# A change to a kernel

A Trainium2 kernel in raw Bass. Each change is traced through the code before it is run; then its result is given, and at the end why.

## The inputs

From the reference program:

~~~python
kernel_name = 'mk_metaformer_d1_conv_nchw96_r4_876c02'
~~~

The reference program's inputs, by name, type and shape:

~~~text
x: float32 [8, 24, 64, 64]
L0_ffn_W1: float32 [96, 24]
L0_ffn_b1: float32 [96]
L0_ffn_W2: float32 [24, 96]
L0_ffn_b2: float32 [24]
~~~

## The kernel

This version passes the check below.

~~~python
import math
from contextlib import ExitStack
from types import SimpleNamespace
import concourse.bass as bass
from concourse import mybir
ALU = mybir.AluOpType
AX_X = mybir.AxisListType.X
AX_XY = mybir.AxisListType.XY
I32 = mybir.dt.int32
ACT = mybir.ActivationFunctionType
F32 = mybir.dt.float32
F16 = mybir.dt.float16
E5M2 = mybir.dt.float8e5
U16 = mybir.dt.uint16
BF16 = mybir.dt.bfloat16
P = 128
B, C, H, W = 8, 24, 64, 64
HIDDEN = 4 * C
HALVES = 2
PIX = B * H * W // P // HALVES
GROUPS = 4
GPIX = PIX // GROUPS
Q = 4
J = GPIX // Q
JP = J // 2
CQ = C * Q
TILES = Q * HIDDEN // P
NG = HALVES * GROUPS
UNITS = 4
UG = NG // UNITS
UPIX = PIX * HALVES // UNITS
SLABS = 2
CB = 2
CS = C // SLABS
QUAD = 32
QUADS = P // QUAD
S_MIN, S_MAX, ALPHA = 1, 5, 5.0
BASE_CUT = [0.5 + math.log(k / (8 - k)) / ALPHA for k in (1, 3, 5, 7)]
ADJ_CUT = [0.5 - math.log(3) / ALPHA, 0.5 + math.log(3) / ALPHA]
NEWTON = 4
EPS_MAG = 1e-6
EPS_V = 1e-6
FLAT = 8e-7
EPS_LN_C = 1e-6
EPS_LN_T = 1e-5
NY = 3
NH = 2
NZ = 2
WARM = 10
ADD_ON_VECTOR = [6, 7]
ADD_ON_POOL = [n for n in range(NG) if n not in ADD_ON_VECTOR]
def metaformer_block(nc, x, consts, w1, b1, w2, b2, out):
    with ExitStack() as ctx:
        def sb(name, shape, dt):
            return ctx.enter_context(nc.sbuf_tensor(name, shape, dt))
        def pb(name, shape, dt):
            return ctx.enter_context(nc.psum_tensor(name, shape, dt))
        def sem(name):
            return ctx.enter_context(nc.semaphore(name))
        X = sb("X", [P, NG, C, GPIX], F32)
        D = sb("D", [P, NG, C, GPIX], F32)
        F = sb("F", [P, NG, C, GPIX], F32)
        SQ = sb("SQ", [P, SLABS, UG, CS * GPIX], F32)
        CST = sb("CST", [P, consts.shape[1]], F32)
        ident = CST[:, 0:P]
        v_flat = CST[:, P:P + PIX]
        mask1 = CST[0:CQ, P + PIX:P + PIX + Q]
        mask2 = CST[:, P + PIX + Q:P + PIX + Q + TILES * Q]
        w1f = sb("w1f", [CQ, HIDDEN], F32)
        w2f = sb("w2f", [P, TILES, C], F32)
        b1f = sb("b1f", [P, TILES], F32)
        b2f = sb("b2f", [P, CQ], F32)
        w1q = sb("w1q", [CQ, Q, HIDDEN], E5M2)
        w2q = sb("w2q", [P, TILES, C, Q], E5M2)
        b1e = sb("b1e", [P, TILES], E5M2)
        b2e = sb("b2e", [P, CQ], E5M2)
        b1q = sb("b1q", [P, TILES], F32)
        b2q = sb("b2q", [P, CQ], F16)
        identq = sb("identq", [P, P], BF16)
        warm = sb("warm", [P, 512], BF16)
        eps0 = sb("eps0", [P, 1], F32)
        epsc = sb("epsc", [P, 1], F32)
        epst = sb("epst", [P, 1], F32)
        fac = sb("fac", [P, HALVES, PIX], F32)
        vinv = sb("vinv", [P, PIX], F32)
        xg = sb("xg", [P, HALVES, PIX], F32)
        quad = sb("quad", [P, QUAD], F32)
        peak = sb("peak", [QUAD, P], F32)
        peak1 = sb("peak1", [QUAD, 1], F32)
        uneven = sb("uneven", [QUAD, 1], I32)
        quad_t = sb("quad_t", [P, QUAD], F32)
        quad_r = sb("quad_r", [P, 1], F32)
        spread = sb("spread", [P, QUAD], F32)
        turned = sb("turned", [P, PIX], F32)
        pad_a = sb("pad_a", [P, 2, W + 2], F32)
        pad_b = sb("pad_b", [P, 2, W + 2], F32)
        flat_a = sb("flat_a", [P, 2, W], F32)
        flat_b = sb("flat_b", [P, 2, W], F32)
        root = sb("root", [P, 2, W], F32)
        rng = sb("rng", [P, 1], F32)
        rinv = sb("rinv", [P, 1], F32)
        quarter = sb("quarter", [P, 4], F32)
        base = sb("base", [P, 4], F32)
        stride = sb("stride", [P, W, 8], F32)
        hit = sb("hit", [P, W, 8], F32)
        left = sb("left", [P, 1, 8], F32)
        m = sb("m", [P, UNITS, UPIX], F32)
        xsum = sb("xsum", [P, UNITS, UPIX], F32)
        res = sb("res", [P, UNITS, UPIX], F32)
        var = sb("var", [P, UNITS, UPIX], F32)
        std = sb("std", [P, UNITS, UPIX], F32)
        r = sb("r", [P, UNITS, UPIX], F32)
        a = sb("a", [P, UNITS, UPIX], F32)
        k = sb("k", [P, UNITS, UPIX], F32)
        k2 = sb("k2", [P, UNITS, UPIX], F32)
        std2 = sb("std2", [P, UNITS, UPIX], F32)
        g = sb("g", [P, UNITS, UPIX], F32)
        XQ = sb("XQ", [P, 2, JP, CQ, 2], E5M2)
        XT = sb("XT", [CQ, 2, JP * P], BF16)
        Y16 = sb("Y16", [P, NY, J * P], F16)
        H16 = sb("H16", [P, NH, J * P], F16)
        HQ = sb("HQ", [P, 2, TILES, J * P], U16)
        Z1 = sb("Z1", [P, 2, J, CQ], F16)
        Z2 = sb("Z2", [P, NZ, J, CQ], F16)
        pH = pb("pH", [P, 2, J * P], F32)
        pT = pb("pT", [P, JP * P], BF16)
        pY = pb("pY", [P, 2, 512], F32)
        pS = pb("pS", [P, 2, UG, CB, GPIX], F32)
        s_x = [[sem(f"s_x{u}{i}") for i in range(SLABS)] for u in range(UNITS)]
        s_cst = sem("s_cst")
        s_w = sem("s_w")
        s_idq = sem("s_idq")
        s_wq = sem("s_wq")
        s_warm = sem("s_warm")
        s_eps = sem("s_eps")
        s_sum = sem("s_sum")
        s_mean = sem("s_mean")
        s_d = sem("s_d")
        s_sq = sem("s_sq")
        s_ssq = sem("s_ssq")
        s_var = sem("s_var")
        s_std = sem("s_std")
        s_flag = sem("s_flag")
        s_link = sem("s_link")
        s_again = sem("s_again")
        s_gen = [sem(f"s_gen{h}") for h in range(HALVES)]
        def pass_semaphores(i):
            return SimpleNamespace(
                a=sem(f"s_a{i}"), v2=sem(f"s_v2{i}"), std2=sem(f"s_std2{i}"), g=sem(f"s_g{i}"),
                ad=sem(f"s_ad{i}"), xad=[sem(f"s_xad{i}{n}") for n in range(NG)],
                xq=sem(f"s_xq{i}"), t=sem(f"s_t{i}"), xt=sem(f"s_xt{i}"), h=sem(f"s_h{i}"),
                y16=sem(f"s_y16{i}"), h16=sem(f"s_h16{i}"), hq=sem(f"s_hq{i}"),
                y=sem(f"s_y{i}"), z1=sem(f"s_z1{i}"), z2=sem(f"s_z2{i}"),
                res=sem(f"s_res{i}"), resv=sem(f"s_resv{i}"), out=sem(f"s_out{i}"))
        flat_pass, uneven_pass = pass_semaphores(0), pass_semaphores(1)
        def is_uneven(eng):
            eng.wait_ge(s_flag, 1)
            return eng.value_load(uneven[0:1, :]) != 0
        def result_ready(eng, s, n):
            if n in ADD_ON_VECTOR:
                eng.wait_ge(s.resv, ADD_ON_VECTOR.index(n) + 1)
            else:
                eng.wait_ge(s.res, ADD_ON_POOL.index(n) + 1)
        block = ctx.enter_context(nc.Block())
        @block.sync
        def _(sp):
            def store(s):
                for n in range(NG):
                    result_ready(sp, s, n)
                    sp.dma_start(out[n], F[:, n]).then_inc(s.out, 16)
            sp.dma_start(CST[:, 0:P], consts[:, 0:P]).then_inc(s_cst, 16)
            for u in range(UNITS):
                for i in range(SLABS):
                    sp.dma_start(X[:, u * UG:(u + 1) * UG, i * CS:(i + 1) * CS, :],
                                 x[u * UG:(u + 1) * UG, :, i * CS:(i + 1) * CS, :].rearrange("n p c s -> p n (c s)")
                                 ).then_inc(s_x[u][i], 16)
            store(flat_pass)
            uneven_map = is_uneven(sp)
            sp.wait_ge(flat_pass.out, 16 * NG)
            with sp.If(uneven_map):
                store(uneven_pass)
                sp.wait_ge(uneven_pass.out, 16 * NG)
        @block.gpsimd
        def _(pool):
            def add_conv(s, n):
                if n % UG == 0:
                    pool.wait_ge(s.a, n // UG + 1)
                pool.wait_ge(s_d, SLABS * (n // UG + 1))
                au = a[:, n // UG].rearrange("p (g s) -> p g s", g=UG)[:, n % UG, None, :].broadcast_to([P, C, GPIX])
                nc.gpsimd.tensor_tensor(F[:, n], D[:, n], au, ALU.mult).then_inc(s.ad, 1)
                pool.wait_ge(s.ad, n + 1)
                pool.dma_start(F[:, n], X[:, n], accum_op=ALU.add).then_inc(s.xad[n], 16)
            def add_ffn(s, n):
                pool.wait_ge(s.xad[n], 16)
                pool.wait_ge(s.z2, n + 1)
                fv = F[:, n].rearrange("p c (q j) -> p (c q) j", j=J)
                nc.gpsimd.tensor_tensor(fv, fv, Z2[:, n % NZ].rearrange("p j k -> p k j"), ALU.add).then_inc(s.res, 1)
            def residual(s):
                for n in range(NG + 1):
                    if n < NG:
                        add_conv(s, n)
                    if n >= 1 and n - 1 in ADD_ON_POOL:
                        add_ffn(s, n - 1)
            nc.gpsimd.memset(eps0[:], 1.0).then_inc(s_eps, 1)
            nc.gpsimd.memset(epsc[:], EPS_LN_C).then_inc(s_eps, 1)
            nc.gpsimd.memset(epst[:], EPS_LN_T).then_inc(s_eps, 1)
            residual(flat_pass)
            uneven_map = is_uneven(pool)
            with pool.If(uneven_map):
                pool.wait_ge(flat_pass.out, 16 * NG)
                residual(uneven_pass)
        @block.scalar
        def _(act):
            def square(u, i):
                act.wait_ge(s_d, u * SLABS + i + 1)
                if u >= 1:
                    act.wait_ge(s_ssq, u)
                nc.scalar.activation(SQ[:, i], D[:, u * UG:(u + 1) * UG, i * CS:(i + 1) * CS, :]
                                     .rearrange("p g c s -> p g (c s)"), ACT.Square).then_inc(s_sq, 1)
            def root(u):
                act.wait_ge(s_var, u + 1)
                nc.scalar.activation(std[:, u], var[:, u], ACT.Sqrt, bias=epsc[:], scale=1.0 / C).then_inc(s_std, 1)
            def root2(s, u):
                act.wait_ge(s.v2, u + 1)
                nc.scalar.activation(std2[:, u], k2[:, u], ACT.Sqrt, bias=epst[:], scale=1.0 / C).then_inc(s.std2, 1)
            def first_layer_out(s, u):
                act.wait_ge(s.h, u + 1)
                if u >= NY:
                    act.wait_ge(s.h16, u - NY + 1)
                nc.scalar.activation(Y16[:, u % NY], pH[:, u % 2], ACT.Copy).then_inc(s.y16, 1)
            def second_layer_out(s, n):
                act.wait_ge(s.y, n + 1)
                if n >= 2:
                    act.wait_ge(s.z2, n - 1)
                nc.scalar.activation(Z1[:, n % 2].rearrange("p (a j) k -> p a (j k)", a=2),
                                     pY[:, :, 0:J // 2 * CQ], ACT.Copy).then_inc(s.z1, 1)
            def groups(s, first):
                if first:
                    for i in range(SLABS):
                        square(0, i)
                    root(0)
                root2(s, 0)
                for n in range(NG):
                    u = n // UG
                    for t in range(TILES):
                        if u + 1 < UNITS and n % UG == 1 and t == 0 and first:
                            root(u + 1)
                        first_layer_out(s, n * TILES + t)
                        if u + 1 < UNITS and n % UG == 1 and t == 0:
                            root2(s, u + 1)
                        if t == 0 and n >= 1:
                            second_layer_out(s, n - 1)
                        if u + 1 < UNITS:
                            if first and n % UG == 0 and t >= 1:
                                square(u + 1, t - 1)
                second_layer_out(s, NG - 1)
            act.dma_start(w1f[:], w1).then_inc(s_w, 16)
            act.dma_start(w2f[:], w2).then_inc(s_w, 16)
            act.dma_start(b1f[:], b1).then_inc(s_w, 16)
            act.dma_start(b2f[:], b2).then_inc(s_w, 16)
            act.dma_start(CST[:, P:], consts[:, P:]).then_inc(s_w, 16)
            act.wait_ge(s_eps, 3)
            nc.scalar.activation(eps0[:], eps0[:], ACT.Sqrt)
            groups(flat_pass, True)
            uneven_map = is_uneven(act)
            with act.If(uneven_map):
                groups(uneven_pass, False)
        @block.tensor
        def _(pe):
            def channel_sum(u, i):
                pe.wait_ge(s_x[u][i], 16)
                if u >= 1:
                    pe.wait_ge(s_var, u)
                for c in range(i * CS, (i + 1) * CS, CB):
                    last = nc.tensor.matmul(pS[:, 0], ident, X[:, u * UG:(u + 1) * UG, c:c + CB, :],
                                            start=(c == 0), stop=(c == C - CB))
                if i == SLABS - 1:
                    last.then_inc(s_sum, 1)
            def square_sum(u, i):
                pe.wait_ge(s_sq, u * SLABS + i + 1)
                if i == 0:
                    pe.wait_ge(s_mean, u + 1)
                for c in range(0, CS, CB):
                    last = nc.tensor.matmul(pS[:, 1], ident, SQ[:, i, :, c * GPIX:(c + CB) * GPIX],
                                            start=(i == 0 and c == 0), stop=(i == SLABS - 1 and c == CS - CB))
                if i == SLABS - 1:
                    last.then_inc(s_ssq, 1)
            def transpose_group(s, n):
                pe.wait_ge(s.xq, n + 1)
                if n >= 1:
                    pe.wait_ge(s.xt, n)
                for j in range(JP):
                    last = nc.tensor.transpose(pT[0:CQ, j * P:(j + 1) * P],
                                               XQ[:, n % 2, j].rearrange("p k b -> p (k b)").bitcast(BF16), identq[:])
                last.then_inc(s.t, 1)
            def first_layer(s, n, t):
                u = n * TILES + t
                if t == 0:
                    pe.wait_ge(s.xt, n + 1)
                if u >= 2:
                    pe.wait_ge(s.y16, u - 1)
                for b in range(2):
                    last = nc.tensor.matmul(pH[:, u % 2, b * 512:(b + 1) * 512],
                                            w1q[:].rearrange("k q n -> k (q n)")[:, t * P:(t + 1) * P],
                                            XT[:, n % 2].bitcast(E5M2)[:, b::2],
                                            start=True, stop=True)
                last.then_inc(s.h, 1)
            def second_layer(s, n):
                pe.wait_ge(s.hq, (n + 1) * TILES)
                if n >= 1:
                    pe.wait_ge(s.z1, n)
                for j in range(J):
                    for t in range(TILES):
                        last = nc.tensor.matmul(pY[:, j // (J // 2), j % (J // 2) * CQ:(j % (J // 2) + 1) * CQ],
                                                HQ[:, n % 2, t, j * P:(j + 1) * P].bitcast(E5M2)[:, 0::2],
                                                w2q[:, t].rearrange("p c q -> p (c q)"),
                                                start=(t == 0), stop=(t == TILES - 1))
                last.then_inc(s.y, 1)
            def groups(s, first):
                if first:
                    for i in range(SLABS):
                        channel_sum(0, i)
                    for i in range(SLABS):
                        square_sum(0, i)
                    pe.wait_ge(s_idq, 1)
                    pe.wait_ge(s_wq, 1)
                    for i in range(SLABS):
                        channel_sum(1, i)
                transpose_group(s, 0)
                for t in range(TILES):
                    first_layer(s, 0, t)
                for n in range(NG):
                    u = n // UG
                    if n + 1 < NG:
                        transpose_group(s, n + 1)
                        first_layer(s, n + 1, 0)
                        first_layer(s, n + 1, 1)
                    second_layer(s, n)
                    if first and n % UG == 0 and u + 1 < UNITS:
                        for i in range(SLABS):
                            square_sum(u + 1, i)
                    if n + 1 < NG:
                        first_layer(s, n + 1, 2)
                    if first and n % UG == 1 and u + 2 < UNITS:
                        for i in range(SLABS):
                            channel_sum(u + 2, i)
            pe.wait_ge(s_warm, 1)
            for i in range(WARM):
                nc.tensor.matmul(pY[:, i % 2], warm[:, 0:P], warm[:], start=True, stop=True)
            pe.wait_ge(s_cst, 16)
            groups(flat_pass, True)
            uneven_map = is_uneven(pe)
            with pe.If(uneven_map):
                groups(uneven_pass, False)
        @block.vector
        def _(dve):
            count = [0]
            def link(ins):
                count[0] += 1
                ins.then_inc(s_link, 1)
                dve.wait_ge(s_link, count[0])
            def mean(u):
                dve.wait_ge(s_sum, u + 1)
                nc.vector.tensor_reduce(xsum[:, u], pS[:, 0].rearrange("p g c s -> p g s c"),
                                        AX_X, ALU.add).then_inc(s_mean, 1)
                dve.wait_ge(s_mean, u + 1)
                link(nc.vector.tensor_scalar(m[:, u], xsum[:, u], 1.0 / C, None, ALU.mult))
            def centre(u, i):
                mb = m[:, u].rearrange("p (g s) -> p g s", g=UG)[:, :, None, :].broadcast_to([P, UG, CS, GPIX])
                nc.vector.tensor_tensor(D[:, u * UG:(u + 1) * UG, i * CS:(i + 1) * CS, :],
                                        X[:, u * UG:(u + 1) * UG, i * CS:(i + 1) * CS, :],
                                        mb, ALU.subtract).then_inc(s_d, 1)
            def unevenness(u):
                xu = xg[:, u // 2, u % 2 * UPIX:(u % 2 + 1) * UPIX]
                link(nc.vector.scalar_tensor_tensor(res[:, u], m[:, u], -float(C), xsum[:, u], ALU.mult, ALU.add))
                link(nc.vector.tensor_tensor(xu, res[:, u], r[:, u], ALU.mult))
                link(nc.vector.tensor_reduce(quad[:, u:u + 1], xu, AX_X, ALU.max, apply_absolute_value=True))
            def flag():
                for q in range(QUADS):
                    last = nc.vector.transpose(peak[:, q * QUAD:(q + 1) * QUAD], quad[q * QUAD:(q + 1) * QUAD, :])
                link(last)
                link(nc.vector.tensor_reduce(peak1[:], peak[:], AX_X, ALU.max))
                link(nc.vector.memset(peak[:], 0.0))
                link(nc.vector.tensor_copy(peak[:, 0:1], peak1[:]))
                link(nc.vector.transpose(peak[:, QUAD:2 * QUAD], peak[:, 0:QUAD]))
                link(nc.vector.tensor_reduce(peak1[:], peak[:, QUAD:2 * QUAD], AX_X, ALU.max))
                nc.vector.tensor_scalar(uneven[0:1, :], peak1[0:1, :], C * FLAT, None, ALU.is_gt).then_inc(s_flag, 1)
            def image_spread(step, op):
                step(nc.vector.transpose(quad_t[:], quad[:]))
                step(nc.vector.tensor_reduce(quad_r[:], quad_t[:], AX_X, op))
                step(nc.vector.tensor_copy(quad_t[:], quad_r[:].broadcast_to([P, QUAD])))
                step(nc.vector.transpose(spread[:], quad_t[:]))
            def to_columns(step, out, rows):
                step(nc.vector.transpose(turned[:], rows))
                step(nc.vector.tensor_copy(out.rearrange("p k (i r) -> p r k i", r=2),
                                           turned[:].rearrange("p (r k i) -> p r k i", r=2, k=2)))
            def to_rows(step, out, columns):
                step(nc.vector.tensor_copy(turned[:].rearrange("p (r k i) -> p r k i", r=2, k=2),
                                           columns.rearrange("p k (i r) -> p r k i", r=2)))
                step(nc.vector.transpose(out, turned[:]))
            def visit_factor(step, h, v):
                step(nc.vector.tensor_scalar(vinv[:], v, EPS_V, None, ALU.add))
                step(nc.vector.reciprocal(vinv[:], vinv[:]))
                step(nc.vector.tensor_tensor(fac[:, h], v, vinv[:], ALU.mult))
            def uneven_visits(h):
                done = [0]
                def step(ins):
                    done[0] += 1
                    ins.then_inc(s_gen[h], 1)
                    dve.wait_ge(s_gen[h], done[0])
                tt, ts, stt = nc.vector.tensor_tensor, nc.vector.tensor_scalar, nc.vector.scalar_tensor_tensor
                for buf in (pad_a, pad_b):
                    step(nc.vector.memset(buf[:], 0.0))
                step(ts(pad_a[:, :, 1:W + 1], xg[:, h].rearrange("p (r w) -> p r w", r=2), 1.0 / C, None, ALU.mult))
                step(tt(flat_a[:], pad_a[:, :, 0:W], pad_a[:, :, 2:W + 2], ALU.subtract))
                step(stt(flat_b[:], pad_a[:, :, 1:W + 1], 2.0, pad_a[:, :, 0:W], ALU.mult, ALU.add))
                step(tt(flat_b[:], flat_b[:], pad_a[:, :, 2:W + 2], ALU.add))
                to_columns(step, pad_a[:, :, 1:H + 1], flat_a[:].rearrange("p r w -> p (r w)"))
                to_columns(step, pad_b[:, :, 1:H + 1], flat_b[:].rearrange("p r w -> p (r w)"))
                step(nc.vector.memset(pad_a[:, :, 0:1], 0.0))
                step(stt(flat_a[:], pad_a[:, :, 1:H + 1], 2.0, pad_a[:, :, 0:H], ALU.mult, ALU.add))
                step(tt(flat_a[:], flat_a[:], pad_a[:, :, 2:H + 2], ALU.add))
                step(tt(flat_b[:], pad_b[:, :, 0:H], pad_b[:, :, 2:H + 2], ALU.subtract))
                step(tt(flat_a[:], flat_a[:], flat_a[:], ALU.mult))
                step(tt(flat_b[:], flat_b[:], flat_b[:], ALU.mult))
                step(tt(flat_a[:], flat_a[:], flat_b[:], ALU.add))
                step(ts(flat_a[:], flat_a[:], EPS_MAG, None, ALU.add))
                step(nc.vector.tensor_single_scalar(root[:].bitcast(I32), flat_a[:].bitcast(I32), 1,
                                                    ALU.logical_shift_right))
                step(ts(root[:].bitcast(I32), root[:].bitcast(I32), float(0x1FBD1E00), None, ALU.add))
                for _ in range(NEWTON):
                    step(nc.vector.reciprocal(flat_b[:], root[:]))
                    step(tt(flat_b[:], flat_b[:], flat_a[:], ALU.mult))
                    step(tt(root[:], root[:], flat_b[:], ALU.add))
                    step(ts(root[:], root[:], 0.5, None, ALU.mult))
                step(nc.vector.tensor_reduce(quad[:, 0:1], root[:], AX_XY, ALU.max))
                step(nc.vector.tensor_reduce(quad[:, 1:2], root[:], AX_XY, ALU.min))
                step(ts(quad[:, 1:2], quad[:, 1:2], -1.0, None, ALU.mult))
                image_spread(step, ALU.max)
                step(tt(rng[:], spread[:, 0:1], spread[:, 1:2], ALU.add))
                step(ts(rinv[:], rng[:], EPS_MAG, None, ALU.add))
                step(nc.vector.reciprocal(rinv[:], rinv[:]))
                step(ts(rng[:], rng[:], 0.0, None, ALU.is_gt))
                step(tt(rinv[:], rinv[:], rng[:], ALU.mult))
                step(nc.vector.memset(pad_a[:], 0.0))
                step(ts(pad_a[:, :, 1:H + 1], root[:], spread[:, 1:2], rinv[:], ALU.add, ALU.mult))
                step(nc.vector.tensor_reduce(quad[:, 0:4].rearrange("p (k l) -> p k l", k=2),
                                             pad_a[:, :, 1:H + 1].rearrange("p k (l i) -> p k l i", l=2),
                                             AX_X, ALU.add))
                image_spread(step, ALU.add)
                step(nc.vector.memset(quad[:], 0.0))
                step(ts(quarter[:].rearrange("p (l k) -> p l k", l=2), spread[:, 0:4].rearrange("p (k l) -> p l k", k=2),
                        4.0 / (H * W), None, ALU.mult))
                step(ts(base[:], quarter[:], BASE_CUT[0], 1.0, ALU.is_lt, ALU.add))
                for cut, op in zip(BASE_CUT[1:], (ALU.is_le, ALU.is_lt, ALU.is_le)):
                    step(stt(base[:], quarter[:], cut, base[:], op, ALU.add))
                step(tt(flat_a[:], pad_a[:, :, 0:H], pad_a[:, :, 1:H + 1], ALU.add))
                step(tt(flat_a[:], flat_a[:], pad_a[:, :, 2:H + 2], ALU.add))
                step(nc.vector.memset(pad_b[:], 0.0))
                to_rows(step, flat_b[:].rearrange("p r w -> p (r w)"), flat_a[:])
                step(nc.vector.tensor_copy(pad_b[:, :, 1:W + 1], flat_b[:]))
                step(tt(flat_a[:], pad_b[:, :, 0:W], pad_b[:, :, 1:W + 1], ALU.add))
                step(tt(flat_a[:], flat_a[:], pad_b[:, :, 2:W + 2], ALU.add))
                step(ts(flat_a[:], flat_a[:], 1.0 / 9.0, None, ALU.mult))
                step(ts(flat_b[:], flat_a[:], ADJ_CUT[0], -1.0, ALU.is_lt, ALU.mult))
                step(stt(flat_b[:], flat_a[:], ADJ_CUT[1], flat_b[:], ALU.is_gt, ALU.add))
                to_columns(step, flat_a[:], flat_b[:].rearrange("p r w -> p (r w)"))
                for d, adj in enumerate((flat_b, flat_b, flat_a, flat_a)):
                    walk = stride[:, :, 2 * d:2 * d + 2].rearrange("p l k -> p k l")
                    if d % 2:
                        walk = walk[:, :, ::-1]
                    step(ts(walk, adj[:], base[:, d:d + 1], float(S_MIN), ALU.add, ALU.max))
                step(ts(stride[:], stride[:], float(S_MAX), None, ALU.min))
                step(nc.vector.memset(left[:], 0.0))
                at = done[0]
                with dve.Fori(0, W) as pos:
                    dve.wait_ge(s_gen[h], 2 * pos + at)
                    stt(hit[:, bass.ds(pos, 1), :], left[:], 0.0, stride[:, bass.ds(pos, 1), :],
                        ALU.is_equal, ALU.mult).then_inc(s_gen[h], 1)
                    dve.wait_ge(s_gen[h], 2 * pos + at + 1)
                    stt(left[:], left[:], -1.0, hit[:, bass.ds(pos, 1), :], ALU.add, ALU.add).then_inc(s_gen[h], 1)
                done[0] += 2 * W
                dve.wait_ge(s_gen[h], done[0])
                step(ts(hit[:], hit[:], 0.0, None, ALU.is_gt))
                way = [hit[:, :, 2 * d:2 * d + 2].rearrange("p l k -> p k l") for d in range(4)]
                step(tt(flat_a[:], way[2], way[3][:, :, ::-1], ALU.add))
                to_rows(step, flat_b[:].rearrange("p r w -> p (r w)"), flat_a[:])
                step(tt(flat_b[:], flat_b[:], way[0], ALU.add))
                step(tt(flat_b[:], flat_b[:], way[1][:, :, ::-1], ALU.add))
                visit_factor(step, h, flat_b[:].rearrange("p r w -> p (r w)"))
            def inverse_std(u):
                dve.wait_ge(s_ssq, u + 1)
                nc.vector.tensor_reduce(var[:, u], pS[:, 1].rearrange("p g c s -> p g s c"),
                                        AX_X, ALU.add).then_inc(s_var, 1)
                dve.wait_ge(s_std, u + 1)
                link(nc.vector.reciprocal(r[:, u], std[:, u]))
            def factors(s, chain, u):
                fu = fac[:, u // 2, u % 2 * UPIX:(u % 2 + 1) * UPIX]
                nc.vector.tensor_tensor(a[:, u], fu, r[:, u], ALU.mult).then_inc(s.a, 1)
                dve.wait_ge(s.a, u + 1)
                chain(nc.vector.tensor_scalar(k[:, u], a[:, u], 1.0, None, ALU.add))
                chain(nc.vector.tensor_tensor(k2[:, u], k[:, u], k[:, u], ALU.mult))
                nc.vector.tensor_tensor(k2[:, u], k2[:, u], var[:, u], ALU.mult).then_inc(s.v2, 1)
            def factors2(s, chain, u):
                dve.wait_ge(s.std2, u + 1)
                chain(nc.vector.reciprocal(std2[:, u], std2[:, u]))
                nc.vector.tensor_tensor(g[:, u], k[:, u], std2[:, u], ALU.mult).then_inc(s.g, 1)
                dve.wait_ge(s.g, u + 1)
            def quantize(s, n):
                u, i = divmod(n, UG)
                if n >= 2:
                    dve.wait_ge(s.t, n - 1)
                dv = D[:, n].rearrange("p c (k j) -> p c k j", j=JP)
                gv = g[:, u, i * GPIX:(i + 1) * GPIX].rearrange("p (k j) -> p k j", j=JP)[:, None].broadcast_to([P, C, 2 * Q, JP])
                ov = XQ[:, n % 2].rearrange("p j (c q) b -> p c (q b) j", q=Q)
                nc.vector.tensor_tensor(ov, dv, gv, ALU.mult, saturate=False).then_inc(s.xq, 1)
            def transposed_out(s, n):
                dve.wait_ge(s.t, n + 1)
                if n >= 2:
                    dve.wait_ge(s.h, (n - 1) * TILES)
                nc.vector.tensor_copy(XT[:, n % 2], pT[0:CQ]).then_inc(s.xt, 1)
            def bias_relu(s, u):
                dve.wait_ge(s.y16, u + 1)
                if u >= NH:
                    dve.wait_ge(s.hq, u - NH + 1)
                nc.vector.tensor_scalar(H16[:, u % NH], Y16[:, u % NY], b1q[:, u % TILES:u % TILES + 1], 0.0,
                                        ALU.add, ALU.max).then_inc(s.h16, 1)
            def quantize_hidden(s, u):
                n, t = divmod(u, TILES)
                dve.wait_ge(s.h16, u + 1)
                if n >= 2:
                    dve.wait_ge(s.y, n - 1)
                nc.vector.tensor_scalar(HQ[:, n % 2, t], H16[:, u % NH].bitcast(U16), 1.0 / 256, None,
                                        ALU.mult).then_inc(s.hq, 1)
            def second_bias(s, n):
                dve.wait_ge(s.z1, n + 1)
                if n >= NZ:
                    result_ready(dve, s, n - NZ)
                nc.vector.tensor_tensor(Z2[:, n % NZ], Z1[:, n % 2], b2q[:, None, :].broadcast_to([P, J, CQ]),
                                        ALU.add).then_inc(s.z2, 1)
                if n in ADD_ON_VECTOR:
                    dve.wait_ge(s.z2, n + 1)
                    dve.wait_ge(s.xad[n], 16)
                    fv = F[:, n].rearrange("p c (q j) -> p (c q) j", j=J)
                    nc.vector.tensor_tensor(fv, fv, Z2[:, n % NZ].rearrange("p j k -> p k j"),
                                            ALU.add).then_inc(s.resv, 1)
            def groups(s, chain, first):
                if first:
                    inverse_std(0)
                factors(s, chain, 0)
                factors2(s, chain, 0)
                quantize(s, 0)
                quantize(s, 1)
                transposed_out(s, 0)
                if first:
                    unevenness(0)
                    mean(1)
                for n in range(NG):
                    u = n // UG
                    stats = u + 1 < UNITS
                    for t in range(TILES):
                        if first and stats and n % UG == 0 and t < SLABS:
                            centre(u + 1, t)
                        if stats and n % UG == 1 and t == 0:
                            if first:
                                inverse_std(u + 1)
                            factors(s, chain, u + 1)
                        bias_relu(s, n * TILES + t)
                        quantize_hidden(s, n * TILES + t)
                        if t == 0:
                            if stats and n % UG == 1:
                                factors2(s, chain, u + 1)
                                quantize(s, n + 1)
                            if n + 1 < NG:
                                transposed_out(s, n + 1)
                            if n >= 1:
                                second_bias(s, n - 1)
                        if t == 1 and n % UG == 1 and stats:
                            quantize(s, n + 2)
                    if first and n % UG == 1 and stats:
                        unevenness(u + 1)
                        if u + 2 < UNITS:
                            mean(u + 2)
                    if first and n == NG - 2:
                        flag()
                second_bias(s, NG - 1)
            nc.vector.memset(warm[:], 0.0).then_inc(s_warm, 1)
            dve.wait_ge(s_cst, 16)
            nc.vector.tensor_copy(identq[:], ident).then_inc(s_idq, 1)
            link(nc.vector.memset(quad[:], 0.0))
            mean(0)
            for i in range(SLABS):
                centre(0, i)
            dve.wait_ge(s_w, 80)
            for h in range(HALVES):
                visit_factor(link, h, v_flat)
            link(nc.vector.tensor_copy(b1e[:], b1f[:], saturate=False))
            link(nc.vector.tensor_copy(b2e[:], b2f[:], saturate=False))
            link(nc.vector.tensor_copy(b1q[:], b1e[:]))
            link(nc.vector.tensor_copy(b2q[:], b2e[:]))
            nc.vector.tensor_tensor(w1q[:], w1f[:, None, :].broadcast_to([CQ, Q, HIDDEN]),
                                    mask1[:, :, None].broadcast_to([CQ, Q, HIDDEN]), ALU.mult, saturate=False)
            for t in range(TILES):
                last = nc.vector.tensor_tensor(w2q[:, t], w2f[:, t, :, None].broadcast_to([P, C, Q]),
                                               mask2[:, None, t * Q:(t + 1) * Q].broadcast_to([P, C, Q]), ALU.mult,
                                               saturate=False)
            last.then_inc(s_wq, 1)
            groups(flat_pass, link, True)
            uneven_map = is_uneven(dve)
            with dve.If(uneven_map):
                dve.wait_ge(flat_pass.ad, NG)
                for n in range(NG):
                    result_ready(dve, flat_pass, n)
                for h in range(HALVES):
                    uneven_visits(h)
                again = [0]
                def chain(ins):
                    again[0] += 1
                    ins.then_inc(s_again, 1)
                    dve.wait_ge(s_again, again[0])
                groups(uneven_pass, chain, False)
def constants():
    import numpy as np
    ident = np.eye(P, dtype=np.float32)
    i = np.arange(H)
    hits = (i % 4 == 0).astype(np.float32) + ((H - 1 - i) % 4 == 0)
    v = hits[:, None] + hits[None, :]
    v = np.tile(v.reshape(32, PIX), (4, 1))
    mask1 = np.zeros((P, Q), np.float32)
    mask1[:CQ] = np.arange(CQ)[:, None] % Q == np.arange(Q)
    rows = np.arange(TILES)[None, :] * P + np.arange(P)[:, None]
    mask2 = (rows[:, :, None] // HIDDEN == np.arange(Q)).reshape(P, TILES * Q)
    return np.concatenate([ident, v, mask1, mask2], axis=1).astype(np.float32)
def kernel(x, L0_ffn_W1, L0_ffn_b1, L0_ffn_W2, L0_ffn_b2):
    import numpy as np
    import concourse.bacc as bacc
    from concourse.bass_utils import run_bass_kernel_spmd
    xs = np.asarray(x).reshape(HALVES, 4, C, 32, GROUPS, GPIX).transpose(0, 4, 1, 3, 2, 5)
    arrays = {
        "in_x": np.ascontiguousarray(xs.reshape(NG, P, C, GPIX)),
        "in_consts": constants(),
        "in_w1": np.ascontiguousarray(np.repeat(np.asarray(L0_ffn_W1).T, Q, axis=0)),
        "in_b1": np.ascontiguousarray(np.tile(np.asarray(L0_ffn_b1), Q).reshape(TILES, P).T),
        "in_w2": np.ascontiguousarray(np.tile(np.asarray(L0_ffn_W2).T, (Q, 1)).reshape(TILES, P, C).transpose(1, 0, 2)),
        "in_b2": np.ascontiguousarray(np.tile(np.repeat(np.asarray(L0_ffn_b2), Q), (P, 1))),
    }
    nc = bacc.Bacc("TRN2", target_bir_lowering=False, num_devices=1)
    args = [nc.dram_tensor(name, a.shape, mybir.dt.from_np(a.dtype), kind="ExternalInput").ap()
            for name, a in arrays.items()]
    out = nc.dram_tensor("out", (NG, P, C, GPIX), F32, kind="ExternalOutput").ap()
    metaformer_block(nc, *args, out)
    got = run_bass_kernel_spmd(nc, [arrays], core_ids=[0]).results[0]["out"]
    got = got.reshape(HALVES, GROUPS, 4, 32, C, GPIX).transpose(0, 2, 4, 3, 1, 5)
    return np.ascontiguousarray(got.reshape(B, C, H, W))
~~~

## The check

Each version is built for the chip and then run in the instruction-level simulator with its race detector on. The run must end, and the outputs must be finite and agree with the reference within bounds. A version can fail by a data race, a semaphore race, a deadlock, NaN or inf, wrong values, a read of memory that it has not written, or a refusal by the build. The simulator fills memory that was never written with NaN and refuses most reads of bytes that still belong to an earlier tile.

## Change 1, to the kernel above

~~~diff
--- before.py
+++ after.py
@@ -240,19 +240,22 @@
                         square(0, i)
                     root(0)
                 root2(s, 0)
+                if first:
+                    for i in range(SLABS):
+                        square(1, i)
                 for n in range(NG):
-                    u = n // UG
+                    rooted, squared = n // UG + 1, n // UG + 2
                     for t in range(TILES):
-                        if u + 1 < UNITS and n % UG == 1 and t == 0 and first:
-                            root(u + 1)
                         first_layer_out(s, n * TILES + t)
-                        if u + 1 < UNITS and n % UG == 1 and t == 0:
-                            root2(s, u + 1)
+                        if n % UG == 0 and rooted < UNITS:
+                            if first and t == 0:
+                                root(rooted)
+                            if t == 1:
+                                root2(s, rooted)
                         if t == 0 and n >= 1:
                             second_layer_out(s, n - 1)
-                        if u + 1 < UNITS:
-                            if first and n % UG == 0 and t >= 1:
-                                square(u + 1, t - 1)
+                        if first and n % UG == 1 and squared < UNITS and t >= 1:
+                            square(squared, t - 1)
                 second_layer_out(s, NG - 1)
             act.dma_start(w1f[:], w1).then_inc(s_w, 16)
             act.dma_start(w2f[:], w2).then_inc(s_w, 16)
@@ -330,20 +333,20 @@
                 for t in range(TILES):
                     first_layer(s, 0, t)
                 for n in range(NG):
-                    u = n // UG
+                    finished, started = n // UG + 1, n // UG + 2
                     if n + 1 < NG:
                         transpose_group(s, n + 1)
                         first_layer(s, n + 1, 0)
                         first_layer(s, n + 1, 1)
+                    if first and n % UG == 0 and finished < UNITS:
+                        for i in range(SLABS):
+                            square_sum(finished, i)
                     second_layer(s, n)
-                    if first and n % UG == 0 and u + 1 < UNITS:
+                    if first and n % UG == 0 and started < UNITS:
                         for i in range(SLABS):
-                            square_sum(u + 1, i)
+                            channel_sum(started, i)
                     if n + 1 < NG:
                         first_layer(s, n + 1, 2)
-                    if first and n % UG == 1 and u + 2 < UNITS:
-                        for i in range(SLABS):
-                            channel_sum(u + 2, i)
             pe.wait_ge(s_warm, 1)
             for i in range(WARM):
                 nc.tensor.matmul(pY[:, i % 2], warm[:, 0:P], warm[:], start=True, stop=True)
@@ -550,37 +553,41 @@
                 factors(s, chain, 0)
                 factors2(s, chain, 0)
                 quantize(s, 0)
-                quantize(s, 1)
+                if first:
+                    mean(1)
+                    centre(1, 0)
                 transposed_out(s, 0)
                 if first:
+                    centre(1, 1)
+                quantize(s, 1)
+                if first:
                     unevenness(0)
-                    mean(1)
                 for n in range(NG):
-                    u = n // UG
-                    stats = u + 1 < UNITS
+                    finished, started = n // UG + 1, n // UG + 2
                     for t in range(TILES):
-                        if first and stats and n % UG == 0 and t < SLABS:
-                            centre(u + 1, t)
-                        if stats and n % UG == 1 and t == 0:
-                            if first:
-                                inverse_std(u + 1)
-                            factors(s, chain, u + 1)
+                        if n % UG == 0 and finished < UNITS:
+                            if first and t == 0:
+                                inverse_std(finished)
+                            if t == 1:
+                                factors(s, chain, finished)
+                        if first and n % UG == 1 and started < UNITS and t == 0:
+                            mean(started)
                         bias_relu(s, n * TILES + t)
                         quantize_hidden(s, n * TILES + t)
                         if t == 0:
-                            if stats and n % UG == 1:
-                                factors2(s, chain, u + 1)
-                                quantize(s, n + 1)
                             if n + 1 < NG:
                                 transposed_out(s, n + 1)
                             if n >= 1:
                                 second_bias(s, n - 1)
-                        if t == 1 and n % UG == 1 and stats:
-                            quantize(s, n + 2)
-                    if first and n % UG == 1 and stats:
-                        unevenness(u + 1)
-                        if u + 2 < UNITS:
-                            mean(u + 2)
+                        if first and n % UG == 1 and started < UNITS and t < SLABS:
+                            centre(started, t)
+                    if n % UG == 0 and finished < UNITS:
+                        factors2(s, chain, finished)
+                        quantize(s, n + 2)
+                        if first:
+                            unevenness(finished)
+                    if n % UG == 1 and n + 2 < NG:
+                        quantize(s, n + 2)
                     if first and n == NG - 2:
                         flag()
                 second_bias(s, NG - 1)
~~~

### Trace

1. The diff, hunk by hunk.
 - ACT `groups`: `square(1, i)` is added before the loop (SQ, D, `s_d`, `s_ssq`, `s_sq`). `root` moves from odd n to even n, t = 0. `root2` moves to even n, t = 1. Squares of unit n//UG+2 run at odd n, t = 1, 2.
 - PE `groups`: `square_sum(finished)` moves before `second_layer(n)` on even n, and `channel_sum(started)` moves from odd n to even n after `second_layer` (pS halves 0 and 1, `s_sum`, `s_ssq`).
 - DVE prologue: `mean(1)`, `centre(1, 0)` and `centre(1, 1)` come in around `transposed_out(s, 0)`, and `quantize(s, 1)` moves after them (pS, m, D, XQ, `s_mean`, `s_d`, `s.xq`).
 - DVE loop: `inverse_std` moves to even n, t = 0, before `bias_relu`. `factors` moves to even n, t = 1. `mean` moves to odd n, t = 0, with `centre` at t = 0, 1. `factors2`, `quantize` and `unevenness` move to the end of the trip.

2. Constants. PIX = 128, GPIX = 32, J = 8, JP = 4, CQ = 96, TILES = 3, NG = 8, UG = 2, UNITS = 4, UPIX = 64. One half of pS is 2·2·32·4 = 512 bytes, so both halves are 1 KiB and lie in one 2 KiB bank if the tensor starts at a bank. The Trainium skill's PSUM page says that TensorE writing and VectorE reading one bank and quadrant at once is a collision, even at disjoint columns.

3. Can PE write one half of pS while DVE reads the other? The PE order is now C0, S0, C1, S1, C2, S2, C3, S3 (C = `channel_sum`, S = `square_sum`). Each C(u) with u ≥ 1 has `pe.wait_ge(s_var, u)`, so the `inverse_std(u-1)` read is complete. Each S(u) has `pe.wait_ge(s_mean, u + 1)` at i = 0, so the `mean(u)` read is complete. The strict alternation keeps every reader fenced. Each accumulation group is also contiguous on the bank: both slabs of one sum run together, so a `start=True` clears no open group.

4. Is SQ overwritten early by the pre-loop squares? `square(1, i)` has `act.wait_ge(s_ssq, u)`, that is ≥ 1, which fires when S0's last matmul completes. It also waits `s_d` ≥ 3 and ≥ 4, which come from `centre(1, 0)` and `centre(1, 1)`. No overwrite there.

5. Does the prologue progress?
 - PE: C0, S0, the waits on `s_idq` and `s_wq`, then C1 with `s_var` ≥ 1, then `transpose_group(s, 0)` with `s.xq` ≥ 1.
 - DVE: `inverse_std(0)` gives `s_var` = 1 and waits `s_std` ≥ 1, which ACT's `root(0)` supplies. `factors`, `root2(s, 0)`, `factors2` and `quantize(s, 0)` give `s.xq` = 1.
 - DVE: `mean(1)` needs `s_sum` ≥ 2, and C1 gives it. `centre(1, 0)` brings `s_d` to 3. `transposed_out(s, 0)` needs `s.t` ≥ 1 and gives `s.xt` = 1. `centre(1, 1)` brings `s_d` to 4, `quantize(s, 1)` brings `s.xq` to 2, and `unevenness(0)` has r[:, 0] ready.
 - ACT: both squares of unit 1 finish, so `s_sq` = 4. The loop begins with `first_layer_out(s, 0)`.
 - PE: `first_layer(s, 0, 0)` and `(s, 0, 1)` run. `first_layer(s, 0, 2)` needs `s.y16` ≥ 1, which ACT's first `first_layer_out` gives.
 Every engine reaches its loop.

6. DVE, trip n = 0, t = 0, `first` true: `finished` = 1 and 1 < UNITS, so `inverse_std(1)` is the first call. Its first line is `dve.wait_ge(s_ssq, u + 1)`, that is ≥ 2. `s_ssq` is 1, from S0. The second increment can only come from `last.then_inc(s_ssq, 1)` in `square_sum(1, 1)`. Only after this do `bias_relu(s, 0)`, `quantize_hidden(s, 0)` and `transposed_out(s, 1)` follow.

7. PE, trip n = 0: does it reach `square_sum(1, ...)` without DVE? The order is `transpose_group(s, n + 1)`, `first_layer(s, n + 1, 0)`, `first_layer(s, n + 1, 1)`, then `square_sum(finished, i)`.
 - `transpose_group(s, 1)`: `s.xq` ≥ 2 holds after `quantize(s, 1)`, and `s.xt` ≥ 1 holds. It runs and gives `s.t` = 2.
 - `first_layer(s, 1, 0)`: t == 0, so `pe.wait_ge(s.xt, n + 1)` with n = 1 needs `s.xt` ≥ 2. The second increment comes from `transposed_out(s, 1)` on DVE, and `s.xt` stands at 1.

8. The two facts close a cycle. PE waits for `s.xt` ≥ 2, which DVE issues only after `inverse_std(1)`. DVE waits in `inverse_std(1)` for `s_ssq` ≥ 2, which PE issues only after `first_layer(s, 1, 0)`. Could another instruction supply either count? `s.xt` is incremented only in `transposed_out`, and the prologue calls it once, with n = 0. `s_ssq` is incremented only at the end of `square_sum`. `uneven_pass` has its own `xt` and comes later. Could PE pass its wait early? It is a wait in the PE stream; the skill's reorder window only pulls weight loads ahead of matmuls and does not let later program code overtake a wait. No escape exists.

9. What the others do then. ACT issues `first_layer_out(s, 0)` and then sits in `root(1)` on `act.wait_ge(s_var, 2)`, which DVE never sets. GpSimd gets `s.a` = 1 and `s_d` = 4. It forms the conv part of groups 0 and 1, then `add_ffn(s, 0)` waits for `s.z2` ≥ 1, which never comes. SP waits on `s.res`. All queues stop.

10. Is anything met before that? `centre(1, i)` writes D[:, 2:4], which nobody reads before `s_d` 3 and 4: the squares wait for those, and GpSimd's `add_conv` for n = 2 waits for `s_d` ≥ 4. `quantize(s, 1)` writes XQ slot 1, unused so far, and reads g[:, 0] after the wait on `s.g`. `mean(1)` writes xsum and m of unit 1 only, with the link wait before `centre`. No race, unwritten read or new operand form appears in that stretch; the moved calls keep their instruction shapes.

11. Remaining places, briefly. `quantize` in the loop goes 2, 3, 4 and so on in order: n = 0 gives 2 and n = 1 gives 3, as the XQ counts expect. `factors2(1)` at the end of n = 0 follows `factors(1)` at t = 1. `unevenness(3)` at n = 4 precedes `flag()` at n = 6. None of these is reached in the run.

12. Weighing. The cycle between PE in `first_layer(s, 1, 0)` and DVE in `inverse_std(1)` depends on no timing and occurs in the first trip of the flat pass, before any store. No earlier race was found. The forecast is a deadlock.

Verdict before the run: it deadlocks (chance of passing: 2 in 100).

### Result

The version deadlocked.

~~~text
DeadlockException: Deadlock detected!
simulate(): machine quiescent with 12 timeline(s) still parked — deadlock:
  Core 0: DVE waits for PE, PE waits for DVE.
  The program has branches, so an instruction said to be still to come may never run.
  Core 0: DVE is stuck at I-1346 (TensorReduce, kernel.py:496): s_ssq (Sem118) is 1 and must be >= 2. PE I-565 (Matmult, kernel.py:287) would add 1, but comes 17 instructions after I-545, where PE is stuck; 2 more instructions would add to it.
  Core 0: PE is stuck at I-545 (EventSemaphore, just before kernel.py:306): s_xt0 (Sem141) is 1 and must be >= 2. DVE I-1355 (TensorCopy, kernel.py:524) would add 1, but comes 5 instructions after I-1346, where DVE is stuck; 6 more instructions would add to it.
  Core 0: SP is stuck at I-62 (DMACopy, kernel.py:170): s_res0 (Sem149) is 0 and must be >= 1. PL I-117 (TensorTensor, kernel.py:197) would add
~~~

## Why change 1 failed

Another version passed the same check. Against the failing version:

~~~diff
--- before.py
+++ after.py
@@ -334,13 +334,13 @@
                     first_layer(s, 0, t)
                 for n in range(NG):
                     finished, started = n // UG + 1, n // UG + 2
+                    if first and n % UG == 0 and finished < UNITS:
+                        for i in range(SLABS):
+                            square_sum(finished, i)
                     if n + 1 < NG:
                         transpose_group(s, n + 1)
                         first_layer(s, n + 1, 0)
                         first_layer(s, n + 1, 1)
-                    if first and n % UG == 0 and finished < UNITS:
-                        for i in range(SLABS):
-                            square_sum(finished, i)
                     second_layer(s, n)
                     if first and n % UG == 0 and started < UNITS:
                         for i in range(SLABS):
~~~

In trip n = 0, DVE calls `inverse_std(finished)` with `finished` = 1 at t = 0. It stops at `dve.wait_ge(s_ssq, u + 1)`, needing 2, while `square_sum(0, ...)` has given only 1. The second increment stands in PE's `square_sum(1, ...)`, placed after `first_layer(s, n + 1, 0)`. That call does `pe.wait_ge(s.xt, n + 1)` with its own n = 1, needing 2. The prologue gave 1, and the second comes from DVE's `transposed_out(s, 1)`, later in the same trip than `inverse_std(1)`. The message names both sides: I-1346 on `s_ssq`, I-545 on `s_xt0`.

The rule comes from the code: each stream meets its waits in program order, and each awaited increment lies behind the other's wait.

The passing kernel called `inverse_std(u + 1)` at odd n, after `transposed_out(s, 1)` had run at n = 0, so PE could go past `first_layer` and `second_layer` to its `square_sum`.

The repair puts `square_sum(finished, i)` ahead of `transpose_group`. It then needs only `s_sq` 3 and 4 and `s_mean` 2, all supplied by the prologue and ACT's pre-loop squares. This cures the cycle. A chip would hang too: the Trainium skill's page on debugging hangs lists an unsatisfiable set of semaphore waits as a cause.

The trace in hindsight. The forecast was right. Steps 6 to 8 decided it: `s_ssq` at 1 with 2 needed, `s_xt` at 1 with 2 needed, each missing increment behind the other engine's wait. The message gives the same two values and the same pair of engines. Step 9 is borne out for SP, stuck on `s_res0` at 0; its ACT and GpSimd positions follow from the code, but the printed part of the message does not show them. The part of step 3's alternation after C1 and the later `quantize` order in step 11 were not reached in the failing run. The repaired version keeps that order of sums, and its pass agrees with both, without settling anything about a chip.

To carry over. When a wait on one engine is moved earlier in a software-pipelined loop, list what the producing engine must wait for before its increment in that same trip, and check that none of it comes from behind the moved wait.
